# A change to a kernel

A Trainium2 kernel in raw Bass. Each change is traced through the code before it is run; then its result is given, and at the end why.

## The inputs

From the reference program:

~~~python
kernel_name = 'mk_macaron_d1_jaxref_r8_8325b7'
~~~

The reference program's inputs, by name, type and shape:

~~~text
L0_attn_x: float32 [32, 256, 128]
L0_attn_A_log: float32 [128, 16]
L0_attn_B_param: float32 [128, 16]
L0_attn_C_param: float32 [128, 16]
L0_attn_log_dt: float32 [128]
L0_attn_in_w: float32 [256, 128]
L0_attn_in_b: float32 [256]
L0_attn_out_w: float32 [128, 128]
L0_attn_out_b: float32 [128]
L0_attn_ln_g: float32 [128]
L0_attn_ln_b: float32 [128]
L0_ffn_gamma_x: float32 [128]
L0_ffn_gamma_slot: float32 [128]
L0_ffn_slot_embeds: float32 [8, 64, 128]
L0_ffn_w1: float32 [128, 512]
L0_ffn_w2: float32 [512, 128]
~~~

## The kernel

This version passes the check below. Parts that the changes do not touch are left out, as marked.

~~~python
import math
from contextlib import ExitStack
import concourse.bass as bass
from concourse import mybir
F32 = mybir.dt.float32
F32R = mybir.dt.float32r
F16 = mybir.dt.float16
BF16 = mybir.dt.bfloat16
ALU = mybir.AluOpType
ACT = mybir.ActivationFunctionType
AX = mybir.AxisListType.X
P = 128
LN_EPS = 1e-5
RMS_EPS = 1e-12
LOG_A_MIN = math.log(1e-8)
DT_MIN, DT_MAX = 1e-4, 1.0
CLIP = 10.0
HALF = 4096.0
WIDE = 32768.0
SHIFT = math.log(HALF)
ROUND = 2.0 ** -8
def macaron_kernel(nc, x_in, A_log, B_param, C_param, log_dt, in_w, in_b, out_w, out_b,
                   ln_g, ln_b, gamma_x, gamma_slot, slot_embeds, w1, w2, out):
    NB, SEQ, D = x_in.shape
    TT = SEQ // P
    NT = NB * TT
    NS = A_log.shape[1]
    SLOTS = slot_embeds.shape[0] * slot_embeds.shape[1]
    ST = SLOTS // P
    HID = w1.shape[1]
    HT = HID // P
    assert D == P and TT == 2 and ST == 4 and HT == 4 and NB % 2 == 0
    CH = 8
    NCH = D // CH
    RING = 10
    EARLY = 5
    BANKS = 8
    LAG0 = SEQ // 2 - 1
    KP = 384
    XCH = 8
    XB = NB // XCH
    x_dram = x_in.rearrange("b (h p) d -> p (b h) d", p=P)
    out_dram = out.rearrange("b (h p) d -> p (b h) d", p=P)
    resp_dram = nc.dram_tensor("resp_dram", [D, 2, KP], F16, kind="Internal")
    ctx = ExitStack()
    with ctx:
        def sb(name, shape, dt=F32, where=ctx):
            return where.enter_context(nc.sbuf_tensor(name, shape, dt))
        def psum(name, shape):
            return ctx.enter_context(nc.psum_tensor(name, shape, F32))
        def sem(name):
            return ctx.enter_context(nc.semaphore(name))
# ... lines 53 to 75 left out
        rstd = sb("rstd", [P, NT])
        mhalf = sb("mhalf", [P, ST])
        bn6 = sb("bn6", [P, 2, 6])
        bnm = sb("bnm", [P, 2, 6])
# ... lines 80 to 91 left out
        cscale = sb("cscale", [P, 1])
        colmax = sb("colmax", [P, ST], F32)
        ncolmax = sb("ncolmax", [P, ST], BF16)
        ncm = sb("ncm", [P, 2, ST], F32)
        rowmax = sb("rowmax", [P, TT], F32)
        nrowmax = sb("nrowmax", [P, TT], F32)
# ... lines 98 to 105 left out
        hT = sb("hT", [P, HT, SLOTS], F32, ffn)
        E_cTh = sb("E_cTh", [P, 2, ST, SEQ], F16, ffn)
        E_cTl = sb("E_cTl", [P, 2, ST, SEQ], F16, ffn)
        E_c = sb("E_c", [P, TT, SLOTS], F32, ffn)
        sTh = sb("sTh", [P, SLOTS], F32R, ffn)
        sTl = sb("sTl", [P, SLOTS], F32R, ffn)
        slots_n = sb("slots_n", [P, ST, D], F32, ffn)
        xTh = sb("xTh", [P, 2, SEQ], F32R, ffn)
        xTl = sb("xTl", [P, 2, SEQ], F32R, ffn)
        proch = sb("proch", [P, ST, D], F16, ffn)
        procl = sb("procl", [P, ST, D], F16, ffn)
        ffn.close()
        toep_late = sb("toep_late", [P, RING - EARLY, CH, 2, SEQ], F16)
        setup = ExitStack()
        raw_w1 = sb("raw_w1", [P, HID], F32, setup)
        raw_se = sb("raw_se", [P, ST, D], F32, setup)
        raw_in = sb("raw_in", [P, 2, D], F32, setup)
        raw_out = sb("raw_out", [P, D], F32, setup)
# ... lines 124 to 142 left out
        bscale = sb("bscale", [P, 1], F32, setup)
        sq = sb("sq", [P, ST, D], F32, setup)
        ss = sb("ss", [P, ST], F32, setup)
        ms = sb("ms", [P, ST], F32, setup)
        sef = sb("sef", [P, ST], F32, setup)
        se_n = sb("se_n", [P, ST, D], F32, setup)
        w1g = sb("w1g", [P, HID], F32, setup)
        lags = sb("lags", [P, SEQ], F32, setup)
# ... lines 151 to 176 left out
        bankH = psum("bankH", [P, 2, 512])
        bankM = psum("bankM", [P, 2, 512])
        LT = bankT[:, :, :].rearrange("p a (s t) -> p (a s) t", t=SEQ)
        SC = D + 2
# ... lines 181 to 210 left out
        gelu_s = [sem(f"gelu{k}_s") for k in range(HT)]
        proc_ps, proch_s, proc_s = (sem(n) for n in ("proc_ps", "proch_s", "proc_s"))
        out_ps, x_s = sem("out_ps"), sem("x_s")
        mscale_s, rstd_s = sem("mscale_s"), sem("rstd_s")
        xc_s, xm_s, mT_ps, mT_s = (sem(n) for n in ("xc_s", "xm_s", "mT_ps", "mT_s"))
# ... lines 216 to 222 left out
        def steps(eng, body, first, loop_from, loop_to, last):
            for i in range(first, loop_from):
                body(i, i % 2, lambda k, i=i: 0 <= i + k < NB)
            with eng.Fori(0, (loop_to - loop_from) // 2, 1) as j:
                for p in range(2):
                    body(j * 2 + (loop_from + p), (loop_from + p) % 2, lambda k: True)
            for i in range(loop_to, last + 1):
                body(i, i % 2, lambda k, i=i: 0 <= i + k < NB)
        def h_bank(k):
            return (bankH[:, 0, :], bankH[:, 1, :], bankM[:, 0, :], bankH[:, 0, :])[k]
        def i_is(i, n):
            return type(i) is int and i == n
        def tile(t, n=1):
            return x[:, bass.ds(t, n), :]
        FFN1 = dict(first=-3, loop_from=3, loop_to=NB - 3, last=NB + 2)
        FFN2 = dict(first=-4, loop_from=2, loop_to=NB - 4, last=NB - 1)
        def split3(eng, out_ap, ah, al, bh, bl):
            eng.matmul(out_ap, ah, bh, start=True, stop=False)
            eng.matmul(out_ap, ah, bl, start=False, stop=False)
            return eng.matmul(out_ap, al, bh, start=False, stop=True)
        def toep_slot(s):
            return toep_early[:, s, :, :, :] if s < EARLY else toep_late[:, s - EARLY, :, :, :]
        def toeplitz(s, c, part, lag):
            return toep_slot(s)[:, c, part, lag:lag + P]
        def u_part(part, b):
            v = u[:, :, part, :].rearrange("p c (h b) -> p h c b", h=2)
            return v[:, :, :, bass.ds(b, 1)].rearrange("p h c o -> p h (c o)")
        u32 = u[:, :, :, :].rearrange("p c s n -> p (c s n)").bitcast(F32).rearrange("p (c n) -> p c n", n=2 * NB)
        def y_of(c, n):
            return u32[:, bass.ds(c, n), :]
        def conv_bank(g):
            b = (bankH, bankM, bankL, bankT)[g % BANKS // 2]
            return b[:, g % 2, :].rearrange("p (c n) -> p c n", n=2 * NB)
        def conv_chunks(chunk):
            for g in range(NCH):
                chunk(g, g % RING)
        @block.sync
        def _(sp):
            sp.dma_start(raw_se[:, :, :], slot_embeds.rearrange("e t d -> (e t) d")
                         .rearrange("(s p) d -> p s d", p=P)).then_inc(w_se, 16)
            for c in range(XCH):
                sp.dma_start(x[:, c * XB * TT:(c + 1) * XB * TT, :],
                             x_dram[:, c * XB * TT:(c + 1) * XB * TT, :]).then_inc(x_in_s[c], 16)
                if c == 0:
                    sp.dma_start(raw_w1[:, :], w1).then_inc(w_w1, 16)
                    for dst, src in ((Alog, A_log), (Bp, B_param), (Cp, C_param)):
                        sp.dma_start(dst[:, :], src).then_inc(w_ssm, 16)
                    sp.dma_start(ldt[:, :], log_dt.rearrange("(d o) -> d o", o=1)).then_inc(w_ssm, 16)
                    sp.dma_start(raw_w2[:, :, :], w2.rearrange("(k p) d -> p k d", p=P)).then_inc(w_w2, 16)
                if c == 1:
                    sp.dma_start(raw_in[:, :, :], in_w.rearrange("(r p) d -> p r d", p=P)).then_inc(w_io, 16)
                    for r in range(2):
                        sp.dma_start(inb[:, r:r + 1], in_b[r * P:(r + 1) * P].rearrange("(p o) -> p o", o=1))\
                          .then_inc(w_io, 16)
                    sp.dma_start(grow[:, :], ln_g.partition_broadcast(P)).then_inc(w_io, 16)
                    sp.dma_start(brow[:, :], ln_b.partition_broadcast(P)).then_inc(w_io, 16)
                    sp.dma_start(raw_out[:, :], out_w).then_inc(w_io, 16)
                    sp.dma_start(obias[:, :], out_b.partition_broadcast(P)).then_inc(w_io, 16)
            sp.wait_ge(resp_s, 4)
            sp.dma_start(resp_dram[:, :, :], respp[:, :, :]).then_inc(resp_out, 16)
            sp.wait_ge(resp_out, 16)
            sp.wait_ge(mix_set, 1)
            for c in range(NCH):
                s = c % RING
                if EARLY <= c < RING:
                    sp.wait_ge((slots_ps, proc_ps, out_ps)[min(c - EARLY, 2)], NB)
                if c >= RING:
                    sp.wait_ge(conv_ps, c - RING + 1)
                for part in range(2):
                    src = bass.AP(resp_dram, c * CH * 2 * KP + part * KP,
                                  [[1, P], [2 * KP, CH], [1, SEQ]])
                    sp.dma_start(toep_slot(s)[:, :, part, :], src).then_inc(toep_s[s], 16)
            with sp.Fori(0, NB // 2 - 1, 1) as j:
                sp.wait_ge(x_s, j * 2 + (NB + 2))
                sp.dma_start(out_dram[:, bass.ds(j * 4, 4), :], x[:, bass.ds(j * 4, 4), :]).then_inc(stored, 16)
            for b in range(NB - 2, NB):
                sp.wait_ge(x_s, NB + b + 1)
                sp.dma_start(out_dram[:, b * TT:(b + 1) * TT, :], x[:, b * TT:(b + 1) * TT, :]).then_inc(stored, 16)
            sp.wait_ge(stored, 16 * (NB // 2 + 1))
        @block.gpsimd
        def _(pool):
# ... lines 304 to 320 left out
            def link(ins):
                count[0] += 1
                ins.then_inc(pool_seq, 1)
                pool.wait_ge(pool_seq, count[0])
            pool.wait_ge(se_floor, 1)
            pool.tensor_tensor(sef[:, :], ms[:, :], mhalf[:, :], ALU.pow).then_inc(se_scale, 1)
            def decay():
                pool.wait_ge(ssm_exp, 2)
                link(pool.tensor_scalar(dt[:, :], expdt[:, :], DT_MIN, DT_MAX, ALU.max, ALU.min))
                link(pool.tensor_scalar(logA[:, :], expA[:, :], dt[:, 0:1], -1.0, ALU.mult, ALU.mult))
                pool.tensor_scalar(logA[:, :], logA[:, :], LOG_A_MIN, 0.0, ALU.max, ALU.min).then_inc(logA_s, 1)
            def w1_parts():
                pool.wait_ge(w_w1, 32)
                link(pool.tensor_tensor(w1g[:, :], raw_w1[:, :], gxcol[:, :].to_broadcast([P, HID]), ALU.mult))
                pool.wait_ge(w1h_s, 1)
                pool.tensor_tensor(w1l[:, :], w1g[:, :], w1h[:, :].bitcast(F32), ALU.subtract).then_inc(w1_s, 1)
# ... lines 337 to 349 left out
            def response(q):
                n = NS // 4
                pool.wait_ge(powers_s, (q + 1) * n)
                mine = powers[:, q * n:(q + 1) * n, :]
                link(pool.tensor_tensor(mine, mine, cb[:, q * n:(q + 1) * n].unsqueeze(2).to_broadcast([P, n, SEQ]),
                                        ALU.mult))
                while n > 1:
                    n //= 2
                    link(pool.tensor_tensor(mine[:, 0:n, :], mine[:, 0:n, :], mine[:, n:2 * n, :], ALU.add))
                if q > 0:
                    so_far = powers[:, 0, :] if q == 1 else resp[:, :]
                    link(pool.tensor_tensor(resp[:, :], so_far, mine[:, 0, :], ALU.add))
            def response_parts():
                pool.memset(respp[:, :, 0:LAG0], 0.0).then_inc(resp_s, 1)
                pool.memset(respp[:, :, LAG0 + SEQ:KP], 0.0).then_inc(resp_s, 1)
                pool.tensor_copy(respp[:, 0, LAG0:LAG0 + SEQ], resp[:, :]).then_inc(resp_s, 1)
                pool.wait_ge(resp_s, 3)
                pool.tensor_tensor(respp[:, 1, LAG0:LAG0 + SEQ], resp[:, :], respp[:, 0, LAG0:LAG0 + SEQ],
                                   ALU.subtract).then_inc(resp_s, 1)
            def centred(dst, b, done, value):
                t = b * TT
                pool.tensor_tensor(dst, tile(t, TT), nmean[:, bass.ds(t, TT)].unsqueeze(2).to_broadcast([P, TT, D]),
                                   ALU.add).then_inc(done, 1)
                pool.wait_ge(done, value)
            def ffn_scale(base, i, par, has):
                if has(3):
                    pool.wait_ge(var_s, i + (base + 4))
                    pool.tensor_tensor(scale_x[:, 1 - par, :], floor_var[:, 1 - par, :], mhalf[:, 0:TT], ALU.pow)\
                        .then_inc(scale_s, 1)
            def xn_parts(base, i, par, has):
                if has(2):
                    pool.wait_ge(xn_s, i + (base + 3))
                    if has(0):
                        pool.wait_ge(slots_ps, i + (base + 1))
                    pool.tensor_tensor(xnh[:, par, :, 0:D], xn[:, par, :, :],
                                       zero[:, :].unsqueeze(2).to_broadcast([P, TT, D]), ALU.add).then_inc(xnh_s, 1)
                    pool.wait_ge(xnh_s, i + (base + 3))
                    pool.tensor_tensor(xnl[:, par, :, :], xn[:, par, :, :], xnh[:, par, :, 0:D], ALU.subtract)\
                        .then_inc(xnp_s, 1)
# ... lines 389 to 422 left out
            def residual(i, has):
                c = i + 4
                if has(3):
                    pool.wait_ge(upd_s, c)
                centred(res[:, :, :], c, rc_s, i + 5)
                pool.tensor_tensor(res2[:, :, :], res[:, :, :],
                                   rstd[:, bass.ds(c * TT, TT)].unsqueeze(2).to_broadcast([P, TT, D]),
                                   ALU.mult).then_inc(res_s, 1)
                pool.wait_ge(res_s, i + 5)
                pool.tensor_tensor(resb[:, :, :], res2[:, :, :], obias[:, :].unsqueeze(1).to_broadcast([P, TT, D]),
                                   ALU.add).then_inc(resb_s, 1)
# ... lines 434 to 454 left out
        def _(act):
# ... lines 456 to 458 left out
            act.wait_ge(w_se, 16)
            for s in range(ST):
                e = act.activation(sq[:, s, :], raw_se[:, s, :], ACT.Square, accum_out=ss[:, s:s + 1])
            e.then_inc(se_sum, 1)
# ... lines 463 to 475 left out
            def second_half(base, i):
                act.wait_ge(sT_ps, i + (base + 1))
                act.activation(sTh[:, :], bankM[:, 0, :], ACT.Copy).then_inc(sTh_s, 1)
                for k in range(HT):
                    act.wait_ge(h_ps[k], i + (base + 1))
                    act.activation(hT[:, k, :], h_bank(k), ACT.Gelu).then_inc(gelu_s[k], 1)
            def combine_weights(base, i, nxt):
                act.wait_ge(nrmax_s, i + (base + 2))
                for t in range(TT):
                    act.activation(E_c[:, t, :], bankL[:, t, :], ACT.Exp, bias=nrowmax[:, t:t + 1],
                                   accum_out=rowsum[:, nxt, t:t + 1]).then_inc(Ec_s[t], 1)
            def parts(base, i, nxt, has):
# ... lines 488 to 492 left out
                if has(0):
                    act.wait_ge(proc_ps, i + (base + 1))
                    act.activation(proch[:, :, :].rearrange("p s d -> p (s d)"), bankH[:, 1, :], ACT.Copy)\
                       .then_inc(proch_s, 1)
                if has(1):
                    for t in range(TT):
                        act.activation(E_d[:, t, :], bankL[:, t, :], ACT.Exp).then_inc(Ed_s[t], 1)
            def transposed_weights(base, i, nxt):
                act.wait_ge(EcT_ps, i + (base + 2))
                act.activation(E_cTh[:, nxt, :, :], LT, ACT.Copy, scale=HALF).then_inc(EcTh_s, 1)
                act.wait_ge(rslot_s, i + (base + 2))
                for s in range(2):
                    e = act.activation(slots_n[:, 2 + s, :], slot_ps[:, 1, s, 0:D], ACT.Copy, scale=rslot[:, 1, s:s + 1])
                e.then_inc(slots_s[1], 1)
            def body1(i, par, has):
# ... lines 508 to 515 left out
                if has(-2):
                    uz = bankM[:, 0, :].rearrange("p (h r c) -> p h r c", h=2, r=2)
                    act.wait_ge(uz_ps, i - 1)
                    act.activation(u_part(0, i - 2), uz[:, :, 0, :], ACT.Copy).then_inc(uh_s, 1)
# ... lines 520 to 526 left out
            def body2(i, par, has):
                if has(0):
                    second_half(NB, i)
                if has(1):
                    combine_weights(NB, i, 1 - par)
                if has(4):
                    act.wait_ge(ygT_ps, i + 5)
                    act.activation(mT[:, 0:SEQ], bankH[:, 0, 0:SEQ], ACT.Copy).then_inc(ygT_s, 1)
                parts(NB, i, 1 - par, has)
                if has(1):
                    transposed_weights(NB, i, 1 - par)
            steps(act, body1, **FFN1)
            act.sem_inc(y_s, BANKS)
            def take_y(g, s):
                act.wait_ge(conv_ps, g + 1)
                act.activation(y_of(g * CH, CH), conv_bank(g), ACT.Copy).then_inc(y_s, 1)
# ... lines 543 to 545 left out
        def _(dve):
            count = [0]
            def link(ins):
                count[0] += 1
                ins.then_inc(dve_seq, 1)
                dve.wait_ge(dve_seq, count[0])
# ... lines 552 to 561 left out
            dve.tensor_tensor(se_n[:, :, :], raw_se[:, :, :],
                              gslot[:, :].unsqueeze(1).to_broadcast([P, ST, D]), ALU.mult).then_inc(se_row, 1)
            dve.wait_ge(se_sum, 1)
            dve.tensor_scalar(ms[:, :], ss[:, :], 1.0 / D, RMS_EPS * RMS_EPS / D, ALU.mult, ALU.max).then_inc(se_floor, 1)
            def slots_scale():
                dve.wait_ge(se_row, 1)
                dve.wait_ge(se_scale, 1)
                for s in range(ST):
                    e = dve.tensor_scalar(se_n[:, s, :], se_n[:, s, :], sef[:, s:s + 1], None, ALU.mult)
                e.then_inc(se_row, 1)
            def slots_parts():
                dve.wait_ge(seT_ps, 1)
                link(dve.tensor_copy(seh[:, :], bankH[:, 0, :]))
                dve.tensor_tensor(sel[:, :], bankH[:, 0, :], seh[:, :].bitcast(F32), ALU.subtract).then_inc(se_s, 1)
            def in_rows():
                dve.wait_ge(w_io, 112)
                link(dve.tensor_tensor(inw[:, :, :], raw_in[:, :, :],
                                       brow[:, :].unsqueeze(1).to_broadcast([P, 2, D]), ALU.mult))
                link(dve.reduce_sum(bias[:, :], inw[:, :, :], AX))
                link(dve.tensor_tensor(bias[:, :], bias[:, :], inb[:, :], ALU.add))
                link(dve.tensor_tensor(inw[:, :, :], raw_in[:, :, :],
                                       grow[:, :].unsqueeze(1).to_broadcast([P, 2, D]), ALU.mult))
                link(dve.tensor_tensor(insq[:, 0, :], inw[:, 0, :], inw[:, 0, :], ALU.mult))
                link(dve.reduce_sum(n2[:, :], insq[:, 0, :], AX))
                dve.tensor_scalar(n2[:, :], n2[:, :], float(D) * 1.01, 1e-30, ALU.mult, ALU.max).then_inc(n2_s, 1)
# ... lines 587 to 592 left out
                                              op0=ALU.mult, op1=ALU.add))
                link(dve.tensor_scalar(ubound[:, :], ubound[:, :], 1.0 / HALF, None, ALU.mult))
                link(dve.reciprocal(rub[:, :], ubound[:, :]))
                link(dve.tensor_scalar(inw[:, 0, :], inw[:, 0, :], rub[:, 0:1], None, ALU.mult))
                link(dve.tensor_scalar(bias[:, 0:1], bias[:, 0:1], rub[:, 0:1], None, ALU.mult))
                dve.wait_ge(cbs_s, 1)
                dve.tensor_scalar(oscale[:, :], ubound[:, :], cbs[:, 0:1], None, ALU.mult).then_inc(in_row, 1)
            def in_parts():
                dve.wait_ge(inT_ps, 1)
                dve.tensor_copy(brep[:, :], bankH[:, 0, 0:2 * D]).then_inc(bias_s, 1)
                dve.tensor_copy(inT[:, :], bankM[:, 0, 0:2 * D])
                dve.tensor_scalar(outT[:, :], bankM[:, 0, 2 * D:3 * D], oscale[:, 0:1], None, ALU.mult)\
                   .then_inc(inT_s, 1)
            def bias_parts():
                dve.wait_ge(bias_s, 1)
                link(dve.tensor_copy(binh[:, :], brep[:, :]))
                link(dve.tensor_tensor(brep[:, :], brep[:, :], binh[:, :].bitcast(F32), ALU.subtract))
                dve.tensor_copy(binh[64:P, :], brep[64:P, :]).then_inc(mix_set, 1)
            def proc_bound():
                dve.wait_ge(bound_ps, 1)
                link(dve.reduce_max(w2max[:, :], bankH[:, 1, 0:D], AX))
                link(dve.tensor_tensor(b2[:, :], w2max[:, :], bankH[:, 1, D:D + 1], ALU.mult))
                dve.tensor_scalar(b2[:, :], b2[:, :], D * 1.01 / (WIDE * WIDE), 1e-30, ALU.mult, ALU.max)\
                   .then_inc(b2_s, 1)
            def w2_scale():
                dve.wait_ge(rb_s, 1)
                dve.wait_ge(w_w2, 16)
                dve.tensor_scalar(w2s[:, :, :], raw_w2[:, :, :], rb[:, 0:1], None, ALU.mult).then_inc(w2_s, 1)
                link(dve.reciprocal(bscale[:, :], rb[:, :]))
                link(dve.tensor_scalar(cscale[:, :], bscale[:, :], 0.5 / HALF, None, ALU.mult))
            def silu_z(i):
                z_b = z[:, :, bass.ds(i - 3, 1), :].rearrange("p h o c -> p h (o c)")
                dve.wait_ge(e_s, i - 2)
                dve.tensor_scalar(upd[:, :, :], sig[:, :, :], 1.0, None, ALU.add).then_inc(e1_s, 1)
                dve.wait_ge(e1_s, i - 2)
                dve.reciprocal(rsig[:, :, :], upd[:, :, :]).then_inc(sig_s, 1)
                dve.wait_ge(sig_s, i - 2)
                dve.wait_ge(zc_s, i - 2)
                dve.tensor_tensor(z_b, z_b, rsig[:, :, :], ALU.mult).then_inc(z_s, 1)
            def negate_rowmax(base, i):
                dve.wait_ge(rmax_s, i + (base + 2))
                dve.tensor_scalar(nrowmax[:, :], rowmax[:, :], -1.0, None, ALU.mult).then_inc(nrmax_s, 1)
            def ffn_body(base, i, par, has):
                first = base == 0
                nxt = 1 - par
                if has(1):
                    if first and has(-1):
                        dve.wait_ge(x_s, i)
                    if not first and has(3):
                        dve.wait_ge(mixed, i + 4)
                    dve.wait_ge(L_ps, i + (base + 2))
                    dve.reduce_max(rowmax[:, :], bankL[:, :, :], AX).then_inc(rmax_s, 1)
                    ahead = i_is(i, -1)
                    if ahead:
                        negate_rowmax(base, i)
                    dve.wait_ge(LT_ps, i + (base + 2))
                    dve.reduce_max(colmax[:, :], LT, AX).then_inc(cmax_s, 1)
                    if not ahead:
                        negate_rowmax(base, i)
                    dve.wait_ge(cmax_s, i + (base + 2))
                    for k, slack in enumerate((ROUND, -ROUND)):
                        e = dve.tensor_scalar(ncm[:, k, :], colmax[:, :], -1.0 - slack, SHIFT, ALU.mult, ALU.add)
                    e.then_inc(ncm_s, 1)
                    dve.wait_ge(ncm_s, i + (base + 2))
                    dve.tensor_tensor(ncolmax[:, :], ncm[:, 0, :], ncm[:, 1, :], ALU.min).then_inc(ncmax_s, 1)
                elif first and has(-1):
                    dve.wait_ge(x_s, i)
                elif not first and has(3):
                    dve.wait_ge(mixed, i + 4)
                if first and i_is(i, 1):
                    in_scale()
                if has(2):
                    dve.wait_ge(xT_ps, i + (base + 3))
                    dve.tensor_copy(xTh[:, par, :], bankM[:, 1, 0:SEQ]).then_inc(xTh_s, 1)
                    dve.wait_ge(xTh_s, i + (base + 3))
                    dve.tensor_tensor(xTl[:, par, :], bankM[:, 1, 0:SEQ], xTh[:, par, :].bitcast(F32),
                                      ALU.subtract).then_inc(xT_s, 1)
                if first and i_is(i, -2):
                    slots_parts()
                if first and i_is(i, -1):
                    proc_bound()
                if has(3):
                    if first and type(i) is int and (i + 3) % XB == 0:
                        dve.wait_ge(x_in_s[(i + 3) // XB], 16)
                    if first and i_is(i, 2):
                        for c in range((i + 3) // XB + 1, XCH):
                            dve.wait_ge(x_in_s[c], 16)
                    for t in range(TT):
                        e = dve.bn_stats(bn6[:, t, :], tile((i + 3) * TT + t).rearrange("p o d -> p (o d)"))
                    e.then_inc(bn_s, 1)
                again = first and has(-1)
                if again:
                    for t in range(TT):
                        e = dve.bn_stats(bnm[:, t, :], tile((i - 1) * TT + t).rearrange("p o d -> p (o d)"))
                    e.then_inc(mbn_s, 1)
                if first and i_is(i, 0):
                    in_rows()
                if first and i_is(i, 2):
                    bias_parts()
                draining = type(i) is int and i >= NB
                if first and has(-3) and not draining:
                    silu_z(i)
                if has(3):
                    dve.wait_ge(bn_s, i + (base + 4))
                if again:
                    dve.wait_ge(mbn_s, i)
                if has(0):
                    dve.wait_ge(proch_s, i + (base + 1))
                    dve.tensor_tensor(procl[:, :, :].rearrange("p s d -> p (s d)"), bankH[:, 1, :],
                                      proch[:, :, :].rearrange("p s d -> p (s d)"), ALU.subtract).then_inc(proc_s, 1)
                if has(1):
                    for t in range(TT):
                        dve.wait_ge(Ed_s[t], i + (base + 2))
                        e = dve.tensor_tensor(E_dl[:, t, :], E_d[:, t, :], E_dh[:, t, :], ALU.subtract)
                    e.then_inc(Edl_s, 1)
                if has(3):
                    for t in range(TT):
                        e = dve.bn_aggr(mean_var[:, nxt, t, :], bn6[:, t, :])
                    e.then_inc(mv_s, 1)
                if again:
                    for t in range(TT):
                        e = dve.bn_aggr(new_mv[:, t, :], bnm[:, t, :])
                    e.then_inc(mag_s, 1)
                if has(3):
                    dve.wait_ge(mv_s, i + (base + 4))
                    dve.tensor_scalar(floor_var[:, nxt, :], mean_var[:, nxt, :, 1],
                                      LN_EPS * RMS_EPS * RMS_EPS / D, None, ALU.max).then_inc(var_s, 1)
                if again:
                    dve.wait_ge(mag_s, i)
                    if has(-3) and not has(3):
                        dve.wait_ge(rstd_s, i - 2)
                    dve.tensor_scalar(mix_var[:, 0, nxt, :], new_mv[:, :, 1], 1.0 + LN_EPS, LN_EPS * LN_EPS,
                                      ALU.mult, ALU.add)
                    dve.tensor_scalar(mix_var[:, 1, nxt, :], new_mv[:, :, 1], LN_EPS, None, ALU.add).then_inc(mvar_s, 1)
                    dve.tensor_scalar(nmean[:, bass.ds((i - 1) * TT, TT)], new_mv[:, :, 0], -1.0, None, ALU.mult)\
                       .then_inc(mvar_s, 1)
                if first and i_is(i, 1):
                    in_parts()
                if first and has(-3) and draining:
                    silu_z(i)
                side = not first and has(4)
                if first and has(-2):
                    uz = bankM[:, 0, :].rearrange("p (h r c) -> p h r c", h=2, r=2)
                    dve.wait_ge(uh_s, i - 1)
                    dve.wait_ge(zc_s, i - 1)
                    dve.tensor_tensor(u_part(1, i - 2), uz[:, :, 0, :], u_part(0, i - 2), ALU.subtract).then_inc(u_s, 1)
                if side:
                    dve.wait_ge(resb_s, i + 5)
                    dve.wait_ge(o_ps, i + 5)
                    dve.tensor_tensor(upd[:, :, :], bankM[:, 0, 0:SEQ].rearrange("p (h d) -> p h d", h=2),
                                      resb[:, :, :], ALU.add).then_inc(upd_s, 1)
                if has(1):
                    dve.wait_ge(slots_ps, i + (base + 2))
                    dve.reciprocal(rslot[:, :, :], slot_ps[:, :, :, D]).then_inc(rslot_s, 1)
                    dve.wait_ge(Ec_s[TT - 1], i + (base + 2))
                    dve.reciprocal(rrow[:, :], rowsum[:, nxt, :]).then_inc(rrow_s, 1)
                    dve.wait_ge(rslot_s, i + (base + 2))
                    dve.tensor_tensor(slots_n[:, 0:2, :], slot_ps[:, 0, :, 0:D],
                                      rslot[:, 0, :].unsqueeze(2).to_broadcast([P, 2, D]), ALU.mult)\
                       .then_inc(slots_s[0], 1)
                if has(1):
                    dve.wait_ge(EcTh_s, i + (base + 2))
                    dve.scalar_tensor_tensor(out=E_cTl[:, nxt, :, :], in0=LT, scalar=HALF, in1=E_cTh[:, nxt, :, :],
                                             op0=ALU.mult, op1=ALU.subtract).then_inc(EcT_s, 1)
                    dve.wait_ge(sTh_s, i + (base + 2))
                    dve.tensor_tensor(sTl[:, :], bankM[:, 0, :], sTh[:, :].bitcast(F32), ALU.subtract).then_inc(sT_s, 1)
                if side:
                    dve.wait_ge(upd_s, i + 5)
                    dve.tensor_scalar(updc[:, :, :], upd[:, :, :], CLIP, -CLIP, ALU.min, ALU.max).then_inc(updc_s, 1)
                if first and i_is(i, -1):
                    w2_scale()
                if has(1):
                    dve.wait_ge(rrow_s, i + (base + 2))
                    dve.tensor_scalar(hrrow[:, nxt, :], rrow[:, :], cscale[:, 0:1], None, ALU.mult).then_inc(hrrow_s, 1)
                if side:
                    dve.wait_ge(updc_s, i + 5)
                    dve.tensor_tensor(tile((i + 4) * TT, TT), tile((i + 4) * TT, TT), updc[:, :, :], ALU.add)\
                       .then_inc(mixed, 1)
                if first and i_is(i, -3):
                    slots_scale()
                if has(3):
                    dve.wait_ge(scale_s, i + (base + 4))
                    for t in range(TT):
                        e = dve.tensor_scalar(xn[:, nxt, t, 0:D].unsqueeze(1), tile((i + 3) * TT + t),
                                              mean_var[:, nxt, t, 0:1], scale_x[:, nxt, t:t + 1],
                                              ALU.subtract, ALU.mult)
                    e.then_inc(xn_s, 1)
                if has(0):
                    dve.wait_ge(hrrow_s, i + (base + 1))
                    dve.wait_ge(out_ps, i + (base + 1))
                    for t in range(TT):
                        n = i * TT + t
                        e = dve.scalar_tensor_tensor(out=tile(n), in0=bankM[:, 1, t * D:(t + 1) * D].unsqueeze(1),
                                                     scalar=hrrow[:, par, t:t + 1], in1=tile(n),
                                                     op0=ALU.mult, op1=ALU.add)
                    e.then_inc(x_s, 1)
            steps(dve, lambda i, par, has: ffn_body(0, i, par, has), **FFN1)
            steps(dve, lambda i, par, has: ffn_body(NB, i, par, has), **FFN2)
        @block.tensor
        def _(pe):
            def combine(par, t):
                dst = bankM[:, 1, t * D:(t + 1) * D]
                for s in range(ST):
                    eh, el = (m[:, par, s, t * P:(t + 1) * P] for m in (E_cTh, E_cTl))
                    pe.matmul(dst, eh, proch[:, s, :], start=(s == 0), stop=False)
                    pe.matmul(dst, eh, procl[:, s, :], start=False, stop=False)
                    e = pe.matmul(dst, el, proch[:, s, :], start=False, stop=(s == ST - 1))
                return e
            def set_up_slots():
                pe.wait_ge(se_row, 2)
                for s in range(ST):
                    e = pe.transpose(bankH[:, 0, s * P:(s + 1) * P], se_n[:, s, :], ident[:, :])
                e.then_inc(seT_ps, 1)
                pe.wait_ge(ones_s, 1)
                pe.wait_ge(wsum_s, 2)
                for k in range(HT):
                    pe.matmul(bankH[:, 1, 0:D], ones[:, :], w2sq[:, k, :], start=(k == 0), stop=(k == HT - 1))
                pe.matmul(bankH[:, 1, D:D + 1], ones[:, :], w1sum[:, :], start=True, stop=True).then_inc(bound_ps, 1)
            def set_up_mixer():
                pe.wait_ge(in_row, 1)
                pe.wait_ge(w_io, 112)
                for r in range(2):
                    pe.transpose(bankM[:, 0, r * D:(r + 1) * D], inw[:, r, :], ident[:, :])
                    pe.matmul(bankH[:, 0, r * D:(r + 1) * D], bias[:, r:r + 1].to_broadcast([P, P]), ident[:, :],
                              start=True, stop=True)
                pe.transpose(bankM[:, 0, 2 * D:3 * D], raw_out[:, :], ident[:, :]).then_inc(inT_ps, 1)
            def logits_begin(base, i, nxt):
                pe.wait_ge(xT_s, i + (base + 2))
                if base == 0 and i_is(i, -1):
                    pe.wait_ge(se_s, 1)
                pe.matmul(bankL[:, 0, :], xTh[:, nxt, 0:P], seh[:, :], start=True, stop=False)
            def logits_end(base, i, par, has):
                nxt = 1 - par
                pe.matmul(bankL[:, 0, :], xTh[:, nxt, 0:P], sel[:, :], start=False, stop=False)
                pe.matmul(bankL[:, 0, :], xTl[:, nxt, 0:P], seh[:, :], start=False, stop=True)
                split3(pe, bankL[:, 1, :], xTh[:, nxt, P:SEQ], xTl[:, nxt, P:SEQ], seh[:, :], sel[:, :])\
                    .then_inc(L_ps, 1)
                if has(0):
                    pe.wait_ge(EcT_s, i + (base + 1))
                for s in range(ST):
                    e = pe.matmul(LT[:, s, :], seh[:, s * P:(s + 1) * P], xTh[:, nxt, :], start=True, stop=True)
                e.then_inc(LT_ps, 1)
            def ffn_body(base, i, par, has):
                first = base == 0
                nxt = 1 - par
                side = has(-2) if first else has(4)
                n_side = i - 1 if first else i + 5
                if has(1):
                    logits_begin(base, i, nxt)
                if has(0):
                    if first and i_is(i, 2):
                        pe.wait_ge(inT_s, 1)
                    if first and has(-3):
                        pe.wait_ge(u_s, i - 2)
                    if not first:
                        pe.wait_ge(upd_s, min(i + 4, NB) if type(i) is int else i + 4)
                    for s in range(ST):
                        if s % 2 == 0:
                            pe.wait_ge(slots_s[s // 2], i + (base + 1))
                        e = pe.transpose(bankM[:, 0, s * P:(s + 1) * P], slots_n[:, s, :], ident[:, :])
                    e.then_inc(sT_ps, 1)
                if has(1):
                    logits_end(base, i, par, has)
                if has(0):
                    pe.wait_ge(sT_s, i + (base + 1))
                    if first and i_is(i, 0):
                        pe.wait_ge(w1_s, 1)
                        pe.wait_ge(w2_s, 1)
                    for k in range(HT):
                        if k == 3:
                            pe.wait_ge(gelu_s[0], i + (base + 1))
                        split3(pe, h_bank(k), w1h[:, k * P:(k + 1) * P], w1l[:, k * P:(k + 1) * P],
                               sTh[:, :], sTl[:, :]).then_inc(h_ps[k], 1)
                if has(2):
                    pe.wait_ge(xn_s, i + (base + 3))
                    if has(-1):
                        pe.wait_ge(x_s, i + base)
                    if has(1):
                        pe.wait_ge(xT_s, i + (base + 2))
                    for t in range(TT):
                        e = pe.transpose(bankM[:, 1, t * P:(t + 1) * P], xn[:, par, t, :], ident[:, :])
                    e.then_inc(xT_ps, 1)
                if first and i_is(i, -2):
                    set_up_slots()
                if has(0):
                    for k in range(2):
                        pe.wait_ge(gelu_s[1 + k], i + (base + 1))
                        project(k)
                if side:
                    if has(0):
                        pe.wait_ge(gelu_s[3], i + (base + 1))
                    if first:
                        pe.wait_ge(xm_s, n_side)
                        for t in range(TT):
                            pe.transpose(bankH[:, 0, t * P:(t + 1) * P], xm[:, t, :], ident[:, :])
                            e = pe.transpose(bankH[:, 0, SEQ + t * P:SEQ + (t + 1) * P], xm[:, t, :], flip[:, :])
                        e.then_inc(mT_ps, 1)
                    else:
                        pe.wait_ge(yg_s, n_side)
                        for t in range(TT):
                            e = pe.transpose(bankH[:, 0, t * P:(t + 1) * P], yg[:, t, :], ident[:, :])
                        e.then_inc(ygT_ps, 1)
                def less_colmax(t):
                    pe.wait_ge(Ec_s[t], i + (base + 2))
                    pe.wait_ge(ncmax_s, i + (base + 2))
                    for s in range(ST):
                        e = pe.matmul(bankL[:, t, s * P:(s + 1) * P], ncolmax[:, s:s + 1].to_broadcast([P, P]),
                                      identb[:, :], start=False, stop=True, skip_group_check=True)
                    e.then_inc(Ld_ps[t], 1)
                if has(0):
                    pe.wait_ge(gelu_s[3], i + (base + 1))
                    project(2)
                for t in range(TT):
                    if has(1):
                        less_colmax(t)
                    if has(0):
                        e = project(3, range(t, 1 + t * (ST - 1)))
                if has(0):
                    e.then_inc(proc_ps, 1)
                if has(1):
                    if first and i_is(i, 1):
                        set_up_mixer()
                    for s in range(ST):
                        for t in range(TT):
                            e = pe.transpose(LT[:, s, t * P:(t + 1) * P], E_c[:, t, s * P:(s + 1) * P], ident[:, :])
                    e.then_inc(EcT_ps, 1)
                if side and first:
                    pe.wait_ge(mT_s, n_side)
                    if i_is(i, 2):
                        pe.wait_ge(mix_set, 1)
                        pe.wait_ge(ones_s, 2)
                    if not has(0):
                        pe.wait_ge(u_s, i - 2)
                    for t in range(TT):
                        dst = bankM[:, 0, t * 2 * D:(t + 1) * 2 * D]
                        pe.matmul(dst, oneh[:, :], binh[:, :], start=True, stop=False, skip_group_check=True)
                        pe.matmul(dst[:, 0:D], mT[:, SEQ + t * P:SEQ + (t + 1) * P], inT[:, 0:D],
                                  start=False, stop=True, skip_group_check=True)
                        e = pe.matmul(dst[:, D:2 * D], mT[:, t * P:(t + 1) * P], inT[:, D:2 * D],
                                      start=False, stop=True, skip_group_check=True)
                    e.then_inc(uz_ps, 1)
                if side and not first:
                    pe.wait_ge(ygT_s, n_side)
                    if not has(0) and has(3):
                        pe.wait_ge(upd_s, i + 4)
                    for t in range(TT):
                        e = pe.matmul(bankM[:, 0, t * D:(t + 1) * D], mT[:, t * P:(t + 1) * P], outT[:, :],
                                      start=True, stop=True)
                    e.then_inc(o_ps, 1)
                def slots_passes(parts, tiles, first_pass, last_pass):
                    for s in tiles:
                        dst = slot_ps[:, s // 2, s % 2, :]
                        for n, (ed, xp, cols) in enumerate(parts):
                            for t in range(TT):
                                e = pe.matmul(dst[:, 0:cols], ed[:, t, s * P:(s + 1) * P], xp[:, nxt, t, :],
                                              start=(first_pass and s % 2 == 0 and n == 0 and t == 0),
                                              stop=(last_pass and t == TT - 1), skip_group_check=True)
                    return e
                if has(1):
                    pe.wait_ge(Edh_s, i + (base + 2))
                    pe.wait_ge(xnp_s, i + (base + 2))
                    if first and i_is(i, -1):
                        pe.wait_ge(b2_s, 1)
                    if first and i_is(i, 1):
                        pe.wait_ge(bias_s, 1)
                    if side:
                        pe.wait_ge(mT_s if first else ygT_s, n_side)
                    hi = ((E_dh, xnh, D + 1), (E_dh, xnl, D))
                    slots_passes(hi, (0, 1), True, False)
                    if has(0):
                        pe.wait_ge(proc_s, i + (base + 1))
                    slots_passes(hi, (2, 3), True, False)
                if has(0):
                    pe.wait_ge(proc_s, i + (base + 1))
                    if has(2):
                        pe.wait_ge(xT_s, i + (base + 3))
                    combine(par, 0)
                if has(1):
                    pe.wait_ge(Edl_s, i + (base + 2))
                    slots_passes(((E_dl, xnh, D + 1),), range(ST), False, True).then_inc(slots_ps, 1)
                if has(0):
                    combine(par, 1).then_inc(out_ps, 1)
            def project(k, tiles=range(ST)):
                for s in tiles:
                    e = pe.matmul(bankH[:, 1, s * D:(s + 1) * D], hT[:, k, s * P:(s + 1) * P], w2s[:, k, :],
                                  start=(k == 0 and s == 0), stop=(k == HT - 1), skip_group_check=True)
                return e
            pe.wait_ge(consts, 11)
            steps(pe, lambda i, par, has: ffn_body(0, i, par, has), **FFN1)
            pe.wait_ge(u_s, NB)
            pe.wait_ge(x_s, NB)
            def convolve(g, s):
                pe.wait_ge(toep_s[s], g // RING * 32 + 32)
                pe.wait_ge(y_s, g + 1)
                for c in range(CH):
                    dst = conv_bank(g)[:, c, :]
                    uc = u[:, bass.ds(g * CH + c, 1), :, :]
                    uh = uc[:, :, 0, :].rearrange("p o n -> p (o n)")
                    ul = uc[:, :, 1, :].rearrange("p o n -> p (o n)")
                    near = [toeplitz(s, c, part, 0) for part in range(2)]
                    far = [toeplitz(s, c, part, P) for part in range(2)]
                    pe.matmul(dst, near[0], uh, start=True, stop=False, skip_group_check=True)
                    pe.matmul(dst, near[0], ul, start=False, stop=False, skip_group_check=True)
                    pe.matmul(dst, near[1], uh, start=False, stop=False, skip_group_check=True)
                    pe.matmul(dst[:, NB:], far[0], uh[:, 0:NB], start=False, stop=False, skip_group_check=True)
                    pe.matmul(dst[:, NB:], far[0], ul[:, 0:NB], start=False, stop=False, skip_group_check=True)
                    e = pe.matmul(dst[:, NB:], far[1], uh[:, 0:NB], start=False, stop=True, skip_group_check=True)
                e.then_inc(conv_ps, 1)
            conv_chunks(convolve)
            steps(pe, lambda i, par, has: ffn_body(NB, i, par, has), **FFN2)
_INS = ['L0_attn_x', 'L0_attn_A_log', 'L0_attn_B_param', 'L0_attn_C_param', 'L0_attn_log_dt', 'L0_attn_in_w',
        'L0_attn_in_b', 'L0_attn_out_w', 'L0_attn_out_b', 'L0_attn_ln_g', 'L0_attn_ln_b', 'L0_ffn_gamma_x',
        'L0_ffn_gamma_slot', 'L0_ffn_slot_embeds', 'L0_ffn_w1', 'L0_ffn_w2']
def kernel(**inputs):
    import numpy as _np
    import concourse.bacc as _bacc
    from concourse import mybir as _mybir
    from concourse.bass_utils import run_bass_kernel_spmd as _run
    nc = _bacc.Bacc("TRN2", target_bir_lowering=False, num_devices=1)
    arrays, args = {}, []
    for name in _INS:
        a = _np.ascontiguousarray(inputs[name])
        arrays[f"in_{name}"] = a
        args.append(nc.dram_tensor(f"in_{name}", a.shape, _mybir.dt.from_np(a.dtype), kind="ExternalInput").ap())
    args.append(nc.dram_tensor("out_x", inputs['L0_attn_x'].shape, _mybir.dt.from_np(_np.dtype("float32")),
                               kind="ExternalOutput").ap())
    macaron_kernel(nc, *args)
    return _run(nc, [arrays], core_ids=[0]).results[0]["out_x"]
~~~

## The check

Each version is built for the chip and then run in the instruction-level simulator with its race detector on. The run must end, and the outputs must be finite and agree with the reference within bounds. A version can fail by a data race, a semaphore race, a deadlock, NaN or inf, wrong values, a read of memory that it has not written, or a refusal by the build. The simulator fills memory that was never written with NaN and refuses most reads of bytes that still belong to an earlier tile. The race detector takes semaphore waits and drains, with what follows from them, as order. Queue order serves between TensorE's matmuls and transposes, except in the row-tile case below; on another engine it does not order a compute instruction's write after an earlier compute instruction's read, whatever the distance. It also counts as data races, when nothing orders them, two engines on one PSUM bank and 32-partition quadrant, reads included; two matmuls from different row tiles of one tiling mode into one bank and quadrant; and two Pool instructions in which different Q7 cores both read or both write the same 16 partitions, the cores being counted from each operand's start partition. A wait on an engine's compute instruction covers its earlier compute instructions. Most reads of SBUF or PSUM bytes last written under another tensor's name are refused, padding included.

## Change 1, to the kernel above

~~~diff
--- before.py
+++ after.py
@@ -790,13 +790,15 @@
             steps(dve, lambda i, par, has: ffn_body(NB, i, par, has), **FFN2)
         @block.tensor
         def _(pe):
-            def combine(par, t):
-                dst = bankM[:, 1, t * D:(t + 1) * D]
+            def combine_hi(par, t):
                 for s in range(ST):
-                    eh, el = (m[:, par, s, t * P:(t + 1) * P] for m in (E_cTh, E_cTl))
-                    pe.matmul(dst, eh, proch[:, s, :], start=(s == 0), stop=False)
-                    pe.matmul(dst, eh, procl[:, s, :], start=False, stop=False)
-                    e = pe.matmul(dst, el, proch[:, s, :], start=False, stop=(s == ST - 1))
+                    for n, m in enumerate((E_cTh, E_cTl)):
+                        pe.matmul(bankM[:, 1, t * D:(t + 1) * D], m[:, par, s, t * P:(t + 1) * P], proch[:, s, :],
+                                  start=(s == 0 and n == 0), stop=False)
+            def combine_lo(par, t):
+                for s in range(ST):
+                    e = pe.matmul(bankM[:, 1, t * D:(t + 1) * D], E_cTh[:, par, s, t * P:(t + 1) * P],
+                                  procl[:, s, :], start=False, stop=(s == ST - 1))
                 return e
             def set_up_slots():
                 pe.wait_ge(se_row, 2)
@@ -963,15 +965,18 @@
                         pe.wait_ge(proc_s, i + (base + 1))
                     slots_passes(hi, (2, 3), True, False)
                 if has(0):
-                    pe.wait_ge(proc_s, i + (base + 1))
                     if has(2):
                         pe.wait_ge(xT_s, i + (base + 3))
-                    combine(par, 0)
+                    pe.wait_ge(proch_s, i + (base + 1))
+                    combine_hi(par, 0)
+                    pe.wait_ge(proc_s, i + (base + 1))
+                    combine_lo(par, 0)
                 if has(1):
                     pe.wait_ge(Edl_s, i + (base + 2))
                     slots_passes(((E_dl, xnh, D + 1),), range(ST), False, True).then_inc(slots_ps, 1)
                 if has(0):
-                    combine(par, 1).then_inc(out_ps, 1)
+                    combine_hi(par, 1)
+                    combine_lo(par, 1).then_inc(out_ps, 1)
             def project(k, tiles=range(ST)):
                 for s in tiles:
                     e = pe.matmul(bankH[:, 1, s * D:(s + 1) * D], hT[:, k, s * P:(s + 1) * P], w2s[:, k, :],
~~~

### Trace

1. The hunks, in order.
- Hunk 1 replaces `combine` by two TensorE functions. `combine_hi` issues `E_cTh`×`proch` and `E_cTl`×`proch` for s = 0..3, and `combine_lo` issues `E_cTh`×`procl`. Both write `bankM[:, 1, t * D:(t + 1) * D]`. The `start` and `stop` flags move.
- Hunk 2a, under `has(0)`, reorders the waits before tile 0: `xT_s`, a new wait on `proch_s`, `combine_hi(par, 0)`, the wait on `proc_s`, `combine_lo(par, 0)`.
- Hunk 2b issues `combine_hi(par, 1)` and `combine_lo(par, 1)`, the latter carrying `out_ps`.

2. Does the sum stay the same? With D = P = 128, SEQ = 256 and ST = 4, the old code issues 12 matmuls per tile: `eh`×`proch`, `eh`×`procl` and `el`×`proch` for each s. The new code issues 4×2 = 8 in `combine_hi` and 4 in `combine_lo`, the same 12 products. Each operand is the old slice: stationary `[128, 128]` F16, moving `[128, 128]` F16, output 128 fp32 columns in PSUM. All are legal TensorE operands, and no buffer is added. Only the order of the fp32 additions differs, a rounding-level effect.

3. Are the accumulation flags sound? `start=(s == 0 and n == 0)` is true on the first matmul of `combine_hi` only, and `stop=(s == ST - 1)` on the last of `combine_lo` only. `bankM[:, 1, :]` is 512 fp32, one bank. Tile 0 uses columns 0..127 and tile 1 columns 128..255. The Trainium skill, page "PSUM — Partial Sum Buffer", states that a first matmul clears the written-bits of the whole bank, on the quadrants it writes, but leaves the data, so two groups open in one bank and quadrant that both begin with `start` would damage each other. Between `combine_hi(par, 0)` and `combine_lo(par, 0)` TensorE executes only `pe.wait_ge(proc_s, ...)`, with no matmul. The group of tile 0 is therefore closed before `slots_passes` and before the `start` of tile 1. That `start` clears the bits of columns 0..127, whose data are final and are afterwards only read by VectorE. No other write enters the bank while a group is open.

4. Is `proch` ready for `combine_hi(par, 0)`? ScalarE writes it: `act.activation(proch..., bankH[:, 1, :], ACT.Copy).then_inc(proch_s, 1)` under `has(0)`, once per batch. The new wait is `proch_s >= i + (base + 1)`. In FFN1, i = 0 needs 1, i = 5 needs 6 and i = NB−1 needs NB. In FFN2, i = 0 needs NB+1 and i = NB−1 needs 2·NB. The count after the copy of step i is i + base + 1 in each case, so the value names that copy. The increment is attached to the activation, which completes the write first.

5. Can the new wait be met by a different increment, or hang? `proch_s` has one printed incrementer, on ScalarE, in steps of 1. The next increment, to i + base + 2, sits behind `act.wait_ge(proc_ps, ...)` of step i+1, and TensorE raises that `proc_ps` only after passing this wait. The copy of step i needs `proc_ps >= i + base + 1`, which TensorE raises earlier in the same body with `e.then_inc(proc_ps, 1)`. The old wait on `proc_s` already implied this value, since VectorE runs `dve.wait_ge(proch_s, i + (base + 1))` before the subtraction that raises `proc_s`. The new wait is weaker than the old one at that point and adds no cycle.

6. Is `procl` ready? VectorE writes it with `dve.tensor_tensor(procl..., bankH[:, 1, :], proch..., ALU.subtract).then_inc(proc_s, 1)`. Its first reader is now `combine_lo(par, 0)`, directly behind `pe.wait_ge(proc_s, i + (base + 1))`. `combine_lo(par, 1)` comes later on the same queue, behind the same wait.

7. What did the moved `proc_s` wait cover for the matmuls now ahead of it? Where `has(1)` and `has(0)` both hold, nothing changes: the earlier lines `if has(0): pe.wait_ge(proc_s, i + (base + 1))` before `slots_passes(hi, (2, 3), True, False)` remain and wait for the same value. That covers i = 0..NB−2, including the whole `Fori` range. Only i = NB−1 of each phase, where `has(1)` is false, runs `combine_hi(par, 0)` without `proc_s`. The next three steps take that trip.

8. Trip i = NB−1, reads of `E_cTh` and `E_cTl`, slot `par`. They are written at step NB−2 as slot `nxt`: `E_cTh` by ScalarE (`EcTh_s`), `E_cTl` by VectorE after `dve.wait_ge(EcTh_s, ...)`, raising `EcT_s`. The explicit `pe.wait_ge(EcT_s, ...)` lies in `logits_end`, which runs under `has(1)` and is skipped on this trip. Is the read then uncovered? Earlier in the body TensorE runs `pe.wait_ge(sT_s, i + (base + 1))` under `has(0)`, value NB + base. VectorE raises `sT_s` to (NB−2) + base + 2 = NB + base with the `sTl` subtraction of step NB−2, the instruction that follows the `E_cTl` write on that engine. The check counts a wait on an engine's instruction as covering its earlier ones, so the `E_cTl` write is covered, and `E_cTh` follows through the `EcTh_s` wait.

9. Trip i = NB−1, writes into `bankM[:, 1]`. Within the FFN steps the printed readers are both on VectorE.
- The `xTh`/`xTl` pair runs under `has(2)`, last at step NB−3. It precedes the `sTl` subtraction of step NB−2 and is covered by `sT_s`.
- The final `scalar_tensor_tensor` of step NB−2 reads `bankM[:, 1, t * D:(t + 1) * D]` and raises `x_s` to NB−1+base. It comes after the `sTl` subtraction, so `sT_s` does not cover it. `pe.wait_ge(x_s, i + base)` lies under `has(2)` and is skipped. The old `proc_s` wait covered it, because the `procl` subtraction of step NB−1 follows that read on VectorE.

10. Does another wait order that read before `combine_hi(par, 0)` at i = NB−1? The TensorE waits ahead of it are taken in turn.
- `slots_s[0]` and `sT_s` are VectorE increments of step NB−2 that precede the read. `slots_s[1]` follows `rslot_s` of step NB−2, also earlier.
- `gelu_s`, `proch_s`: ScalarE, following `sT_ps`, `h_ps` and `proc_ps` of TensorE.
- FFN1 has `side = has(-2)`, true here. `u_s >= i − 2` names VectorE step i−1, ahead of the read. `xm_s` and `mT_s >= i − 1` concern batch i−2, whose update is `x_s` = i−1, one short of the needed i. Their producers are in lines left out. VectorE's `dve.wait_ge(x_s, i)` at step i orders only VectorE.
- FFN2 has `side = has(4)`, false here. `upd_s >= min(i + 4, NB)` = NB names VectorE step NB−5. The printed `body2` at NB−1 runs `second_half` and `parts`, with no wait on VectorE's end of step NB−2. The first lines of `parts` (488 to 492) are left out.

On the printed lines nothing orders VectorE's read of `bankM[:, 1]` at step NB−2 before the `start=True` matmul of step NB−1. The chain from `out_ps` of step NB−2 runs only from TensorE to VectorE. Two engines touch one bank and quadrant unordered, and the write falls on columns 0..127, the bytes being read for t = 0.

11. Remaining places. The next write of `proch` and `procl` follows `proc_ps` of step i+1, which is behind all combine matmuls on TensorE. `out_ps` stays on the last matmul, once per batch.

12. Weighing. Sums, flags, operands and semaphore counts hold, and no hang appears. One fault remains: at i = NB−1 the wait that ordered VectorE's PSUM read before the combine write now stands after `combine_hi(par, 0)`. It rests on missing order, not on timing, so the detector should report it on any schedule, in FFN1 or at the latest in FFN2. The forecast is a data race on `bankM[:, 1]`.

Verdict before the run: it fails with a data race (chance of passing: 8 in 100).

### Result

The version failed with a data race.

~~~text
PsumBankConflict: PSUM bank conflict (core 0): PE WRITE(bankM) and the earlier DVE READ(bankM) both use PSUM bank 7, partitions 0-31, and nothing orders them: the earlier instruction is DVE instruction #1195 and engine PE is only synchronized with DVE instructions through #1192.
Prior Instruction I-1942 : DVE TensorScalarPtr out=[dt.float32@x_set+7808:[[8192, 128], [1, 128]]] in=[dt.float32@bankM_set+640:[[1024, 128], [1, 128]], dt.float32@hrrow_set+1:[[4, 128], [1, 1]], dt.float32@x_set+7808:[[8192, 128], [1, 128]]] op0=AluOpType.mult reverse0=False op1=AluOpType.add reverse1=False apply_transpose=False is_tensor_scalar_addr=False is_scalar_tensor_tensor=True is_tensor_tensor_scan=False negate_second_output=False  update:S[x_s]++1
Current Instruction I-3707 :  PE Matmult wait:S[proch_s]>=32 out=[dt.float32@bankM_set+512:[[1024, 128], [1, 128]]] in=[dt.float16@proch_set:[[512, 128], [1, 128]], dt.float16@E_cTh_set+1024:[[2048, 128], [1, 128]]] start_tensor_calc=True stop_tensor_calc=False tile_size=(128, 128) tile_position=(0, 0) 
~~~

## Trying a fix

Steps 9 and 10 found this. `proch_s`>=32 is i = 31 of FFN1; DVE #1195 reads `bankM_set+640` (t = 1) for `x_set+7808`, tile 61, batch 30. PE knows DVE only through #1192. Waiting for `x_s` supplies the order and keeps `combine_hi` ahead of `proc_s`.

~~~diff
--- before.py
+++ after.py
@@ -968,4 +968,6 @@
                     if has(2):
                         pe.wait_ge(xT_s, i + (base + 3))
+                    if not has(1):
+                        pe.wait_ge(x_s, i + base)
                     pe.wait_ge(proch_s, i + (base + 1))
                     combine_hi(par, 0)
~~~

At i = NB-1 the added wait needs NB-1 in FFN1 and 2*NB-1 in FFN2, exactly the counts after the reads of step NB-2. Their `out_ps` was raised a step earlier, so no cycle forms, and the next `x_s` increment needs this step's `out_ps`. Other trips keep the `proc_s` wait before `slots_passes(hi, (2, 3), True, False)`. A second race hidden behind the first is the main remaining risk, and a small one. Chance of passing: 94 in 100.

The patched version passed the check.

The run confirms that the added `x_s` wait orders the last-trip write after VectorE's read in both phases; the patched version was not run on a chip. It cures the fault, and no printed line shows another place to mend. It gives up overlap of `combine_hi` with that read, which no correct version may have. Whether FFN2 alone would have raced in the failing version was not run.

## Why change 1 failed

The deciding rule, from the check: two engines on one PSUM bank and quadrant need an order, even on disjoint columns. Before the change, `pe.wait_ge(proc_s, i + (base + 1))` ahead of `combine` gave it.

The Trainium skill, page "PSUM — Partial Sum Buffer", states that such an overlap raises `PSUM_COLLISION` and corrupts reads, so a chip is exposed whenever VectorE lags (not run).

The trace in hindsight. The forecast was right. Steps 7, 9 and 10 decided it, and they hold.

Step 10 pointed at the t = 0 read of columns 0..127; the message names the t = 1 read, a conflict by bank on disjoint columns. Step 10 also rested on left-out lines for `xm_s`, `mT_s` and the start of `parts`. The message settles this for FFN1: those lines give no order. The FFN2 race stays not run; the patched version orders that trip too.

To carry over. When a semaphore wait is moved later or swapped for an earlier producer's semaphore, list what it ordered besides its own data, such as a previous step's PSUM read on the same engine. Recheck the last trips, where guards like `has(1)` and `has(2)` drop the waits that hide the gap.
